# A change to a kernel

A Trainium2 kernel in raw Bass. Each change is traced through the code before it is run; then its result is given, and at the end why.

## The inputs

From the reference program:

~~~python
kernel_name = 'mk_recurrent_d2_jaxref_r8_415e50'
~~~

The reference program's inputs, by name, type and shape:

~~~text
L0_attn_x: float32 [8, 512, 128]
L0_attn_Wg: float32 [128, 128]
L0_attn_bg: float32 [128]
L0_attn_Wv: float32 [128, 128]
L0_attn_bv: float32 [128]
L0_attn_Wd: float32 [128, 128]
L0_attn_bd: float32 [128]
L0_ffn_macro_w: float32 [128, 4]
L0_ffn_micro_w: float32 [4, 128, 2]
L0_ffn_gate_w: float32 [8, 128, 256]
L0_ffn_up_w: float32 [8, 128, 256]
L0_ffn_down_w: float32 [8, 256, 128]
L1_attn_Wq: float32 [128, 128]
L1_attn_bq: float32 [128]
L1_attn_Wk: float32 [128, 128]
L1_attn_bk: float32 [128]
L1_attn_Wv: float32 [128, 128]
L1_attn_bv: float32 [128]
L1_attn_Wo: float32 [128, 128]
L1_attn_bo: float32 [128]
L1_ffn_gate_w: float32 [8, 128]
L1_ffn_w1: float32 [8, 128, 128]
L1_ffn_w2: float32 [8, 128, 128]
L1_ffn_w3: float32 [8, 128, 128]
L1_ffn_w1s: float32 [1, 128, 128]
L1_ffn_w2s: float32 [1, 128, 128]
L1_ffn_w3s: float32 [1, 128, 128]
~~~

## The kernel

This version passes the check below. Parts that the changes do not touch are left out, as marked.

~~~python
import math
from contextlib import ExitStack
import concourse.bass as bass
from concourse import mybir
ALU = mybir.AluOpType
ACT = mybir.ActivationFunctionType
AX_X = mybir.AxisListType.X
F32 = mybir.dt.float32
I32 = mybir.dt.int32
U32 = mybir.dt.uint32
F32R = mybir.dt.float32r
P = 128
SEQS = 8
TPS = 4
SEQ = TPS * P
TILES = SEQS * TPS
HALVES = 2
HT = TILES // HALVES
HSEQ = SEQS // HALVES
# ... lines 20 to 35 left out
FT1 = TOPK1 * HT + E1 - 1
QUAD = 4
QUADS = -(-FT1 // QUAD)
# ... lines 39 to 45 stand in the diff
MAGIC = float(1 << 23)
C_ID, C_LOWER, C_CAUSAL, C_ONES = (i * P for i in range(4))
C_FALL = C_CAUSAL + SEQ
# ... lines 49 to 54 left out
):
    ctx = ExitStack()
    with ctx:
        def sb(name, shape, dt=F32):
            return ctx.enter_context(nc.sbuf_tensor(name, shape, dt))
        def sem(name):
            return ctx.enter_context(nc.semaphore(name))
# ... lines 62 to 66 left out
        out_t = out.rearrange("b (t p) d -> b p t d", p=P)
# ... lines 68 to 71 left out
        ps = ctx.enter_context(nc.psum_tensor("ps", [P, 8, 512], F32))
# ... lines 73 to 81 left out
        a1w = sb("a1w", [P, 3 * P])
        a1b = sb("a1b", [P, 3])
        a1bn = sb("a1bn", [P, 2])
        a1b1 = sb("a1b1", [P, 2])
# ... lines 86 to 106 left out
            new = [sb(*b) for b in last]
            return old + (new[:-1] if short > 0 else new)
        xa = sb("xa", [P, TILES, P])
# ... lines 110 to 116 stand in the diff
        sT = sb("sT", [P, TILES, P])
        xn1T = sT[:, :, :].rearrange("p t d -> p (t d)")
        ya = xnT[:, :].rearrange("p (t d) -> p t d", d=P)
# ... lines 120 to 141 left out
        tg, tv, e_qk, gy = in_one_place(
# ... lines 143 to 150 left out
        mv1 = sb("mv1", [P, 2, TPS, 2])
        var1 = sb("var1", [P, 2, TPS])
        rstd1 = sb("rstd1", [P, 2, TPS])
        vo = sb("vo", [P, 2, TPS, P + 1])
        lg = sb("lg", [P, HALVES, HT, E1])
        e1 = sb("e1", [P, HT, E1])
        ahead = sb("ahead", [P, 2 * TPS, E1, E1])
# ... lines 158 to 161 left out
        den = sb("den", [P, TPS])
# ... lines 163 to 187 left out
        sorted1_sb = (sorted1_sb0, sorted1_sb1)
        xnb = (xnb0, sT[:, 0:HT, :])
        lgT, td, scan, rows1_0 = in_one_place(
            [[("lgT", [NR, 2, SEQ], F32), ("td", [P, 2, SEQ], F32), ("scan", [P, 2, SEQ], F32)]],
            [("rows1_0", [P, 24, P], F32)])
        LEFT = TILES - HT - GROUPS + 1
        def row1(h, t, pick_k):
            if h > 0:
                return rows1_1[:, TOPK1 * t + pick_k, :]
            if pick_k > 0:
                return rows1_0[:, t, :]
            return sorted_sb[:, SORTED + t, 0:P] if t < LEFT else rows1_0[:, HT + t - LEFT, :]
        names = """dummy_set warm consts_in attn0_in attn1_in experts0_in down0_in experts1_in zeroed zeroed1 zero_tile pool_const
            chain vars rstds normed turned xnT_ready routed lgT_ready lg_turned scored rows_ready
# ... lines 202 to 208 stand in the diff
            r_turned r_xT r_gu r_sg r_h r_hturned r_hT r_down r_y
            o_sum o_silu o_xo""".split()
        s = {n: sem(n) for n in names}
        x_in = [sem(f"x_in{q}") for q in range(SEQS)]
# ... lines 213 to 219 stand in the diff
        gathered1 = [sem(f"gathered1_{q}") for q in range(SEQS)]
        def wait(eng, name, value):
            if not (isinstance(value, int) and value <= 0):
                eng.wait_ge(s[name] if isinstance(name, str) else name, value)
        FREE = 16
        scattered = [sem(f"scattered{h}") for h in range(HALVES)]
        def seq_of(tiles, q):
# ... lines 227 to 232 stand in the diff
            return slice(CHUNK * c, min(CHUNK * (c + 1), FT1))
        def picks(k):
            h, j = divmod(k, HSEQ)
# ... lines 236 to 238 left out
        def _(sp):
            for q in range(SEQS):
                sp.dma_start(xa[:, TPS * q:TPS * (q + 1), :], x_t[q]).then_inc(x_in[q], 16)
                if q == 0:
                    sp.dma_start(cst[:, :], consts).then_inc(s["consts_in"], 16)
                    sp.dma_start(r0[:, :], router0).then_inc(s["consts_in"], 16)
            sp.dma_start(a0w[:, :], attn0_w).then_inc(s["attn0_in"], 16)
            sp.dma_start(a0b[:, :], attn0_b).then_inc(s["attn0_in"], 16)
            sp.wait_ge(s["zero_tile"], 1)
            sp.dma_start(sorted_rows.rearrange("(p n r) c -> p n (r c)", p=P, r=2),
                         zero_rows[:, :].unsqueeze(1).broadcast_to([P, SORTED // 2, 2 * ROW])).then_inc(s["zeroed"], 16)
            for to, src in ((a1w, attn1_w), (a1b, attn1_b), (wo, wo1), (bo, bo1)):
                sp.dma_start(to[:, :], src).then_inc(s["attn1_in"], 16)
            sp.dma_start(w0_raw[:, :], gate_up0).then_inc(s["experts0_in"], 16)
            sp.dma_start(w0d[:, :], down0).then_inc(s["down0_in"], 16)
            sp.dma_start(vg_w[:, P:P + E1], w13[:, (2 * E1 + 2) * P:]).then_inc(s["experts1_in"], 16)
# ... lines 255 to 259 left out
            sp.dma_start(w13_shared[:, :], w13[:, W13:W13 + 2 * P]).then_inc(s["experts1_in"], 16)
            sp.dma_start(w2s[:, :], w2).then_inc(s["experts1_in"], 16)
            for h in range(HALVES):
                sp.wait_ge(scattered[h], 16 * HT)
                n = slice(FT * h, FT * (h + 1))
                sp.dma_start(sorted_sb[:, n, :], rows_t[:, n, :]).then_inc(sorted_in[h], 16)
            sp.dma_start(sorted1_rows.rearrange("(p n r) c -> p n (r c)", p=P, r=2),
                         zero_rows[:, 0:2 * P].unsqueeze(1).broadcast_to([P, HALVES * FT1 // 2, 2 * P])).then_inc(s["zeroed1"], 16)
            for h in range(HALVES):
                sp.wait_ge(s["f_y"], FT * (h + 1))
                n = slice(FT * h, FT * (h + 1))
                sp.dma_start(y_t[:, n, :], sorted_sb[:, n, 0:P]).then_inc(y_stored[h], 16)
            sp.wait_ge(y_stored[1], 16)
            for h in range(HALVES):
                sp.wait_ge(scattered1[h], 16 * TOPK1 * HT)
                for c in range(CHUNKS):
                    n = chunk_tiles(c)
                    sp.dma_start(sorted1_sb[h][:, n, :],
                                 rows1_t[:, FT1 * h + n.start:FT1 * h + n.stop, :]).then_inc(sorted1_in[h][c], 16)
                for c in range(CHUNKS):
                    n = chunk_tiles(c)
                    sp.wait_ge(s["r_y"], QUADS * h + 2 * (c + 1))
                    sp.dma_start(y1_t[:, FT1 * h + n.start:FT1 * h + n.stop, :],
# ... lines 283 to 290 stand in the diff
        @block.gpsimd
        def _(pool):
            pool.memset(minus_half[:, :], -0.5).then_inc(s["pool_const"], 1)
            pool.memset(zero_rows[:, :], 0.0).then_inc(s["zero_tile"], 1)
            pool.memset(vo[:, :, :, P:P + 1], 1.0).then_inc(s["pool_const"], 1)
            pool.wait_ge(s["pool_const"], 2)
            for q in range(SEQS):
# ... lines 298 to 309 left out
            for g in range(GROUPS):
                pool.wait_ge(s["w0_rounded"], g + 1)
                c = slice(2 * GU0 * g, 2 * GU0 * (g + 1))
                pool.tensor_tensor(w0_rest[:, c], w0_raw[:, c], w0_round[:, c].bitcast(F32),
                                   ALU.subtract).then_inc(s["w0_split"], 1)
            def row_at_hand(n, par):
                wait(pool, "f_turned", n - 1)
                wait(pool, "f_w", n - 1)
# ... lines 318 to 324 left out
            pool.wait_ge(s["slots_ready"], HALVES)
            pool.wait_ge(s["rows_ready"], SEQS)
# ... lines 327 to 333 left out
            def gather(b):
                pool.wait_ge(y_stored[b // HSEQ], 16)
                for t in range(TPS * b, TPS * (b + 1)):
                    pool.indirect_dma_start(
                        ya[:, t, :], None, sorted_y[0:FT * P * (b // HSEQ + 1)],
                        bass.IndirectOffsetOnAxis(ap=slot[:, t:t + 1], axis=0)).then_inc(gathered[b], 16)
            def rstd_of(k):
                pool.wait_ge(s["c_var"], k + 1)
                pool.tensor_tensor(rstd1[:, k % 2, :], var1[:, k % 2, :], minus_half[:, 0:TPS],
                                   ALU.pow).then_inc(s["c_rstd"], 1)
            def scatter1(h, t, pick_k):
                pool.indirect_dma_start(
                    sorted1_rows, bass.IndirectOffsetOnAxis(ap=slot1[:, h, pick_k, t:t + 1], axis=0),
                    row1(h, t, pick_k), None).then_inc(scattered1[h], 16)
            def gather1(k, pick_k):
                h, j = divmod(k, HSEQ)
                for t in range(TPS):
                    pool.indirect_dma_start(
# ... lines 352 to 365 stand in the diff
            gather(7)
            pool.wait_ge(s["zeroed1"], 16)
            pool.wait_ge(s["slots1_ready"], 1)
            for j in range(HSEQ):
                pool.wait_ge(s["c_rows"], j + 1)
                for t in range(TPS * j, TPS * (j + 1)):
                    for pick_k in range(TOPK1):
                        scatter1(0, t, pick_k)
                    if t % 3 == 2 and t < 3 * HSEQ:
                        rstd_of(HSEQ + t // 3)
            pool.wait_ge(s["slots1_ready"], 2)
            for j in range(HSEQ):
                pool.wait_ge(s["c_rows"], HSEQ + j + 1)
# ... lines 379 to 387 left out
        def _(act):
            act.wait_ge(s["dummy_set"], 1)
            nc.scalar.activation(dummy[:, 1:2], dummy[:, 0:1], ACT.Silu).then_inc(s["warm"], 1)
            def xnT_out(h, j):
                act.wait_ge(s["turned"], HSEQ * h + j + 1)
                q = HSEQ * h + j
                nc.scalar.copy(xnT[:, q * SEQ:(q + 1) * SEQ], ps[:, j, :]).then_inc(s["xnT_ready"], 1)
# ... lines 395 to 415 left out
            def rec_tanh(q, par):
                act.wait_ge(s["rec_mm"], q + 1)
                wait(act, "rec_scan", q - 1)
# ... lines 419 to 422 left out
            def rec_out(q, par):
                act.wait_ge(s["rec_turned"], q + 1)
                nc.scalar.copy(seq_of(sT, q), ps[:, 6 + par, :].rearrange("p (t d) -> p t d", d=P)).then_inc(s["rec_out"], 1)
# ... lines 426 to 440 left out
            act.wait_ge(s["rows_ready"], SEQS)
# ... lines 442 to 446 left out
            def gate_silu(n, par):
                act.wait_ge(s["f_gate"], n + 1)
                wait(act, "f_h", n - 1)
# ... lines 450 to 464 left out
            def late_slot(n):
# ... lines 466 to 468 left out
                if n - 1 < SPLIT:
                    h0T_out(n - 1, 1 - n % 2)
                else:
                    h0T_late(n - 1)
                if n - 2 >= SPLIT:
# ... lines 474 to 480 stand in the diff
                act.wait_ge(s["c_turned"], k + 1)
                nc.scalar.copy(xn1T[:, SEQ * k:SEQ * (k + 1)], ps[:, 5, :]).then_inc(s["c_xT"], 1)
            def softmax_exp(h):
                act.wait_ge(s["c_lgm"], 2 * (h + 1))
                wait(act, "c_score", h)
                nc.scalar.activation(e1[:, :, :], lg[:, h, :, :], ACT.Exp).then_inc(s["c_exp"], 1)
            def scaled_rows(k):
                h, j = divmod(k, HSEQ)
                act.wait_ge(s["c_score"], h + 1)
                for t in range(TPS * j, TPS * (j + 1)):
                    nc.scalar.activation(row1(h, t, 1), row1(h, t, 0), ACT.Copy, scale=score[:, 1, t:t + 1])
                for t in range(TPS * j, TPS * (j + 1)):
                    last = nc.scalar.activation(row1(h, t, 0), row1(h, t, 0), ACT.Copy, scale=score[:, 0, t:t + 1])
                last.then_inc(s["c_rows"], 1)
            def qk_relu(k):
# ... lines 496 to 502 stand in the diff
                nc.scalar.activation(e_qk[:, :, :], e_qk[:, :, :], ACT.Exp, scale=-1.0).then_inc(s["c_expq"], 1)
            def shared_silu(k):
                act.wait_ge(s["c_sgate"], k + 1)
                wait(act, "c_hsh", k)
                nc.scalar.activation(hs[:, 0, :], ps[:, 3, :], ACT.Silu).then_inc(s["c_sgs"], 1)
            def shared_out(k):
                act.wait_ge(s["c_sy"], k + 1)
                nc.scalar.copy(seq_of(sT, k), ps[:, 3, :].rearrange("p (t d) -> p t d", d=P)).then_inc(s["c_ysh"], 1)
            sxT_out(0, 0)
            rec_out(SEQS - 2, 0)
            rec_out(SEQS - 1, 1)
            experts0_slot(0, 0, before=0)
            experts0_slot(1, 1)
            with act.Fori(1, SPLIT // 2 - 1) as i:
                experts0_slot(2 * i, 0)
# ... lines 518 to 563 stand in the diff
                w = P * len(quad_tiles(n % QUADS))
                nc.scalar.copy(xsT[:, n % 2, 0:w], ps[:, 6, 0:w]).then_inc(s["r_xT"], 1)
            def routed_silu(n):
# ... lines 567 to 573 stand in the diff
                act.wait_ge(s["r_hturned"], n + 1)
                wait(act, "r_down", n - 1)
                w = P * len(quad_tiles(n % QUADS))
                nc.scalar.copy(hrT[:, n % 2, 0:w], ps[:, 5, 0:w]).then_inc(s["r_hT"], 1)
            for h in range(HALVES):
                n0, n1 = QUADS * h, QUADS * (h + 1)
# ... lines 580 to 587 left out
            def final_silu(k):
                act.wait_ge(s["o_sum"], 2 * (k + 1))
# ... lines 590 to 600 stand in the diff
        def _(pe):
            pe.wait_ge(s["consts_in"], 32)
# ... lines 603 to 607 left out
            def route(h, j):
# ... lines 609 to 612 left out
                pe.matmul(ps[0:NR, 4 + j % 2, :], r0[:, :], xnT[:, q * SEQ:(q + 1) * SEQ],
# ... lines 614 to 646 left out
            def rec_project(q, par):
                wait(pe, "rec_act", q - 1)
# ... lines 649 to 659 left out
            pe.wait_ge(s["scored"], HALVES)
            pe.wait_ge(s["attn1_in"], 16 * 4)
            pe.wait_ge(s["bias1_ready"], 1)
# ... lines 663 to 670 left out
            pe.wait_ge(s["tot_out"], HALVES)
# ... lines 672 to 678 left out
            pe.wait_ge(s["group_ready"], HALVES)
# ... lines 680 to 702 left out
            def down(n, par):
                g = group_of(behind[par])
                pe.wait_ge(s["f_hTs"], n + 1)
                wait(pe, "f_y", n)
# ... lines 707 to 745 left out
            def turn_xn1(k):
                pe.wait_ge(s["c_xn"], k + 1)
                wait(pe, "c_lg", k)
                h, j = divmod(k, HSEQ)
                if h > 0:
                    pe.wait_ge(s["tot1_out"], h)
                for t in range(TPS):
                    last = pe.transpose(ps[:, 5, t * P:(t + 1) * P], row1(h, TPS * j + t, 0), ident)
                last.then_inc(s["c_turned"], 1)
            def logits(k):
                pe.wait_ge(s["c_xT"], k + 1)
                for t in range(TPS):
                    last = pe.matmul(ps[:, 5, t * E1:(t + 1) * E1], xn1T[:, SEQ * k + t * P:SEQ * k + (t + 1) * P],
                                     vg_w[:, P:P + E1], start=True, stop=True)
                last.then_inc(s["c_logit"], 1)
            def place1(h):
                pe.wait_ge(s["counted1"], h + 1)
                pe.wait_ge(s["c_lg"], HSEQ * (h + 1))
                pe.matmul(ps[:, 5, 0:E1], lower, cum1[:, :, HT - 1], start=True, stop=True)
                pe.matmul(ps[:, 5, E1:2 * E1], ones, cum1[:, :, HT - 1], start=True, stop=True).then_inc(s["placed1"], 1)
            pe.reg_load(at_hand[0], group[0:1, 0:1])
            pe.wait_ge(s["rec_out"], FREE + SEQS - 2)
            turn_rows(0, 0)
            rec_turn(SEQS - 2, 0)
            pe.wait_ge(s["rec_act"], SEQS)
            gate(0, 0)
            rec_turn(SEQS - 1, 1)
# ... lines 773 to 775 left out
            pe.wait_ge(s["rec_out"], FREE + SEQS)
            turn_rows(1, 1)
            experts0_slot(1, 1, before=1)
            with pe.Fori(1, SPLIT // 2 - 1) as i:
                experts0_slot(2 * i, 0)
                experts0_slot(2 * i + 1, 1)
            pe.wait_ge(sorted_in[1], 16)
            for n in range(SPLIT - 2, SORTED):
# ... lines 784 to 803 stand in the diff
                last.then_inc(s["c_v"], 1)
            def shared_in(k):
                xT = xn1T[:, SEQ * k:SEQ * (k + 1)]
# ... lines 807 to 827 stand in the diff
                pe.wait_ge(s["c_hsh"], k + 1)
                for t in range(TPS):
# ... lines 830 to 865 stand in the diff
                if q % 2 == 0:
                    pe.wait_ge(sorted1_in[h][q // 2], 16)
                wait(pe, "r_xT", n)
# ... lines 869 to 871 left out
            def gate_up(n):
                h, q = divmod(n, QUADS)
# ... lines 874 to 884 stand in the diff
                pe.wait_ge(s["r_h"], n + 1)
                wait(pe, "r_hT", n)
                for i, t in enumerate(quad_tiles(n % QUADS)):
                    last = pe.transpose(ps[:, 5, i * P:(i + 1) * P], hr[:, n % 2, i * P:(i + 1) * P], ident)
                last.then_inc(s["r_hturned"], 1)
            def routed_down(n):
                pe.wait_ge(s["r_hT"], n + 1)
                wait(pe, "r_y", n)
                for i, t in enumerate(quad_tiles(n % QUADS)):
                    e = pe.snap(of_tile[n % 3][i], min_val=0, max_val=(E1 - 1) * P)
                    last = pe.matmul(ps[:, 7, i * P:(i + 1) * P], hrT[:, n % 2, i * P:(i + 1) * P],
# ... lines 896 to 901 stand in the diff
                pe.wait_ge(s["experts_ready"], h + 1)
                turn_sorted(n0)
# ... lines 904 to 910 left out
                        turn_hidden(n - 1)
                routed_down(n1 - 2)
# ... lines 913 to 924 stand in the diff
            def link(ins):
                chain[0] += 1
# ... lines 927 to 930 left out
            def stats(q):
                tiles = range(TPS * q, TPS * (q + 1))
                dve.wait_ge(x_in[q], 16)
                for t in tiles:
                    last = nc.vector.bn_stats(st[:, t, :], xa[:, t, :])
# ... lines 936 to 1013 left out
            nc.vector.tensor_scalar(a0bh[:, :], a0b[:, :], 0.5, None, ALU.mult).then_inc(s["bias0_ready"], 1)
# ... lines 1015 to 1017 left out
            nc.vector.tensor_scalar(bv_cols[:, :], ones, a1b[:, 2:3], None, ALU.mult).then_inc(s["bias1_ready"], 1)
            def rec_scan(q, par):
                dve.wait_ge(s["rec_act"], q + 1)
                nc.vector.tensor_scalar(td[:, par, :], td[:, par, :], 0.499, 0.5, ALU.mult, ALU.add).then_inc(s["rec_x"], 1)
                nc.vector.scalar_tensor_tensor(tg[:, par, :], tg[:, par, :], 1.0, tv[:, par, :],
                                               ALU.add, ALU.mult).then_inc(s["rec_x"], 1)
                dve.wait_ge(s["rec_x"], 2 * q + 2)
                wait(dve, "rec_turned", q - 1)
                nc.vector.tensor_tensor_scan(scan[:, par, :], td[:, par, :], tg[:, par, :], 0.0,
                                             ALU.mult, ALU.add).then_inc(s["rec_scan"], 1)
# ... lines 1028 to 1041 left out
            def weights(n, par):
                dve.wait_ge(s["f_row"], n + 1)
                wait(dve, "f_h", n - 1)
                nc.vector.tensor_copy(sw[:, par, :], srow[:, par, P:ROW]).then_inc(s["f_w"], 1)
            def rest_of_rows(n, par):
                dve.wait_ge(s["f_xT"], n + 1)
                nc.vector.tensor_tensor(sx_rest[:, par, :], ps[:, 7, 0:P], sx_round[:, par, :].bitcast(F32),
                                        ALU.subtract).then_inc(s["f_xr"], 1)
            def hidden(n, par):
                dve.wait_ge(s["f_sg"], n + 1)
                wait(dve, "f_hT", n - 1)
# ... lines 1053 to 1069 left out
            def hidden_late(n):
                par = n % 2
                dve.wait_ge(s["f_sg"], n + 1)
                wait(dve, "f_hT", n - 1)
# ... lines 1074 to 1079 left out
            def late_slot(n):
                par = n % 2
                if n + 1 < SPLIT:
# ... lines 1083 to 1085 left out
                if n - 2 < SPLIT:
                    result(n - 2)
                if n < SPLIT:
                    hidden(n, par)
                else:
                    hidden_late(n)
# ... lines 1092 to 1097 stand in the diff
                    last = nc.vector.bn_stats(st1[:, k % 2, t, :], xa[:, TPS * k + t, :])
                link(last)
                for t in range(TPS):
                    last = nc.vector.bn_aggr(mv1[:, k % 2, t, :], st1[:, k % 2, t, :])
                link(last)
                nc.vector.tensor_scalar(var1[:, k % 2, :], mv1[:, k % 2, :, 1], LN_EPS, None, ALU.add).then_inc(s["c_var"], 1)
            def normalised(k):
                h, j = divmod(k, HSEQ)
                dve.wait_ge(s["c_rstd"], k + 1)
                for t in range(TPS):
                    last = nc.vector.tensor_scalar(row1(h, TPS * j + t, 0), xa[:, TPS * k + t, :], mv1[:, k % 2, t, 0:1],
                                                   rstd1[:, k % 2, t:t + 1], ALU.subtract, ALU.mult)
                last.then_inc(s["c_xn"], 1)
            def logits_out(k):
                h, j = divmod(k, HSEQ)
                dve.wait_ge(s["c_logit"], k + 1)
                nc.vector.tensor_copy(lg[:, h, TPS * j:TPS * (j + 1), :],
                                      ps[:, 5, 0:TPS * E1].rearrange("p (t e) -> p t e", e=E1)).then_inc(s["c_lg"], 1)
            def ranks(p):
                h, j = divmod(p, 2)
                n = 2 * TPS
                part = slice(n * j, n * (j + 1))
                lp = lg[:, h, part, :]
                dve.wait_ge(s["c_lg"], 2 * (p + 1))
                link(nc.vector.tensor_reduce(rm[:, :], lp, AX_X, ALU.max))
                nc.vector.tensor_tensor(lp, lp, rm[:, :].unsqueeze(2).broadcast_to([P, n, E1]),
                                        ALU.subtract).then_inc(s["c_lgm"], 1)
                pairs = [P, n, E1, E1]
                dve.wait_ge(s["c_lgm"], p + 1)
                link(nc.vector.tensor_tensor(ahead[:, :, :, :], lp.unsqueeze(2).broadcast_to(pairs),
                                             lp.unsqueeze(3).broadcast_to(pairs), ALU.subtract))
                flat = ahead[:, :, :, :].rearrange("p t e o -> p t (e o)")
                before = cst[:, C_BEFORE:CONSTS].unsqueeze(1).broadcast_to([P, n, E1 * E1])
                link(nc.vector.tensor_tensor(flat, flat, before, ALU.is_gt))
                link(nc.vector.tensor_reduce(rank[:, :, :], ahead[:, :, :, :], AX_X, ALU.add))
                nc.vector.tensor_scalar(sel1[:, part, :], rank[:, :, :], float(TOPK1), None, ALU.is_lt)
                for pick_k in range(TOPK1):
                    last = nc.vector.tensor_scalar(oh1[:, pick_k, part, :], rank[:, :, :], float(pick_k), None, ALU.is_equal)
                link(last)
# ... lines 1137 to 1142 left out
            def scores_of(h):
                dve.wait_ge(s["c_exp"], h + 1)
                wait(dve, "c_rows", HSEQ * h)
# ... lines 1146 to 1151 left out
                nc.vector.tensor_tensor(score[:, :, :], score[:, :, :], rs[:, :].unsqueeze(1).broadcast_to([P, TOPK1, HT]),
                                        ALU.mult).then_inc(s["c_score"], 1)
# ... lines 1154 to 1156 left out
            def slots1(h):
# ... lines 1158 to 1163 left out
                link(nc.vector.scalar_tensor_tensor(base1[:, :], base1[:, :], float(P), tot1[:, 0:E1], ALU.mult, ALU.add))
                link(nc.vector.tensor_scalar(base1[:, :], base1[:, :], float(h * FT1 * P - 1), None, ALU.add))
                link(nc.vector.tensor_tensor(where1[:, :, :], cum1[:, :, :],
                                             base1[:, :].unsqueeze(2).broadcast_to([P, E1, HT]), ALU.add))
                link(nc.vector.tensor_tensor(
                    found1[:, :, :, :], oh1[:, :, :, :],
                    where1[:, :, :].rearrange("p e t -> p t e").unsqueeze(1).broadcast_to([P, TOPK1, HT, E1]), ALU.mult))
                link(nc.vector.tensor_reduce(slot1_f[:, :, :], found1[:, :, :, :], AX_X, ALU.add))
                nc.vector.tensor_copy(slot1[:, h, :, :], slot1_f[:, :, :]).then_inc(s["slots1_ready"], 1)
                if h == 0:
                    link(nc.vector.tensor_tensor_scan(tile1[:, :], ones[0:1, 0:FT1], ones[0:1, 0:FT1], -1.0, ALU.mult, ALU.add))
                link(nc.vector.tensor_tensor(past1[:, :, :], tile1[:, :].unsqueeze(2).broadcast_to([1, FT1, E1 - 1]),
                                             ends1[0:1, 0:E1 - 1].unsqueeze(1).broadcast_to([1, FT1, E1 - 1]), ALU.is_ge))
# ... lines 1177 to 1183 stand in the diff
                nc.vector.tensor_tensor(vo[:, k % 2, :, 0:P], ps[:, 2, :].rearrange("p (t c) -> p t c", c=P),
                                        bv_wo[:, :].unsqueeze(1).broadcast_to([P, TPS, P]), ALU.add).then_inc(s["c_vo"], 1)
# ... lines 1186 to 1192 stand in the diff
                dve.wait_ge(s["c_sup"], k + 1)
# ... lines 1194 to 1221 stand in the diff
            def routed_out(n):
                h, q = divmod(n, QUADS)
                dve.wait_ge(s["r_down"], n + 1)
                tiles = quad_tiles(q)
                nc.vector.tensor_copy(sorted1_sb[h][:, tiles.start:tiles.stop, :],
                                      ps[:, 7, 0:P * len(tiles)].rearrange("p (t c) -> p t c", c=P)).then_inc(s["r_y"], 1)
            def total(k):
                dve.wait_ge(gathered1[k], 16 * TPS * TOPK1)
                dve.wait_ge(s["c_ysh"], k + 1)
                sums = fy[:, 2 * TPS * (k % 2):2 * TPS * (k % 2) + TPS, :]
                nc.vector.tensor_tensor(sums, seq_of(sT, k), picks(k)[:, 0], ALU.add).then_inc(s["o_sum"], 1)
                dve.wait_ge(s["o_sum"], 2 * k + 1)
                nc.vector.tensor_tensor(sums, sums, picks(k)[:, 1], ALU.add).then_inc(s["o_sum"], 1)
            def result1(k):
# ... lines 1236 to 1243 stand in the diff
            experts0_slot(0, 0, before=0)
            experts0_slot(1, 1, before=1)
            with dve.Fori(1, SPLIT // 2 - 1) as i:
                experts0_slot(2 * i, 0)
                experts0_slot(2 * i + 1, 1)
# ... lines 1249 to 1306 stand in the diff
                    routed_hidden(n)
                    if n > n0 + 1:
# ... lines 1309 to 1322 stand in the diff
                    result1(k - 1)
            result1(SEQS - 1)
# ... lines 1325 to 1374 left out
~~~

## The check

Each version is built for the chip and then run in the instruction-level simulator with its race detector on. The run must end, and the outputs must be finite and agree with the reference within bounds. A version can fail by a data race, a semaphore race, a deadlock, NaN or inf, wrong values, a read of memory that it has not written, or a refusal by the build. The simulator fills memory that was never written with NaN and refuses most reads of bytes that still belong to an earlier tile.

## Change 1, to the kernel above

~~~diff
--- before.py
+++ after.py
@@ -39,7 +39,8 @@
 CHUNK = 2 * QUAD
 CHUNKS = -(-FT1 // CHUNK)
 SPLIT = 20
-FRONT_AT = 26
+GATED_AT = (25, 27, 29, 31)
+TURNED_AT = (28, 30, 32, 34)
 LN_EPS = 1e-5
 TOPK_EPS = 1e-9
 ATT_EPS = 1e-6
@@ -110,7 +111,7 @@
         xnT = sb("xnT", [P, SEQS * SEQ])
         sorted_sb, sorted1_sb0, xo = in_one_place(
             [[("sorted_sb", [P, FT + TILES, ROW], F32)]],
-            [("sorted1_sb0", [P, FT1, P], F32), ("xo", [P, SEQ], F32)])
+            [("sorted1_sb0", [P, FT1, P], F32), ("xo", [P, 2, SEQ], F32)])
         rows = sorted_sb[:, FT:FT + TILES, :]
         slot = sb("slot", [P, TILES], U32)
         group = sb("group", [1, SORTED], I32)
@@ -202,7 +203,7 @@
             counted placed tot_out slots_ready group_ready bias0_ready bias1_ready
             rec_mm rec_act rec_x rec_scan rec_turned rec_out fused fused_out
             w0_rounded w0_split f_row f_turned f_w f_xT f_xr f_gate f_up f_sg f_h f_hT f_hTs f_down f_y
-            c_gy c_var c_rstd c_xn c_turned c_xT c_logit c_lg c_lgm c_exp c_score c_rows
+            c_gy c_var c_rstd c_xnp c_xn c_turned c_xT c_logit c_lg c_lgm c_exp c_score c_rows
             c_q c_k c_relu c_expq c_qkT c_v c_vo
             c_a c_at c_num c_s1 c_sgate c_sup c_sgs c_hsh c_sy c_ysh
             counted1 placed1 tot1_out slots1_ready experts_ready
@@ -213,7 +214,7 @@
         sorted_in = [sem(f"sorted_in{h}") for h in range(HALVES)]
         y_stored = [sem(f"y_stored{h}") for h in range(HALVES)]
         gathered = [sem(f"gathered{q}") for q in range(SEQS)]
-        o_stored = sem("o_stored")
+        o_stored = [sem(f"o_stored{par}") for par in range(2)]
         scattered1 = [sem(f"scattered1_{h}") for h in range(HALVES)]
         sorted1_in = [[sem(f"sorted1_in{h}_{c}") for c in range(CHUNKS)] for h in range(HALVES)]
         y1_stored = [sem(f"y1_stored{h}") for h in range(HALVES)]
@@ -227,6 +228,8 @@
             return tiles[:, bass.ds(q * TPS, TPS), :]
         def tile_at(tiles, n):
             return tiles[:, bass.ds(n, 1), :].rearrange("p o c -> p (o c)")
+        AT_BANK = (0, 6)
+        GU_BANK = (3, 0)
         def quad_tiles(q):
             return range(QUAD * q, min(QUAD * (q + 1), FT1))
         def chunk_tiles(c):
@@ -283,8 +286,9 @@
                                  sorted1_sb[h][:, n, :]).then_inc(y1_stored[h], 16)
             for k in range(SEQS):
                 sp.wait_ge(s["o_xo"], k + 1)
-                sp.dma_start(out_t[k], xo[:, :].rearrange("p (t d) -> p t d", d=P)).then_inc(o_stored, 16)
-            sp.wait_ge(o_stored, 16 * SEQS)
+                sp.dma_start(out_t[k], xo[:, k % 2, :].rearrange("p (t d) -> p t d", d=P)).then_inc(o_stored[k % 2], 16)
+            for par in range(2):
+                sp.wait_ge(o_stored[par], 16 * SEQS // 2)
             for h in range(HALVES):
                 sp.wait_ge(y_stored[h], 16)
                 sp.wait_ge(y1_stored[h], 16 * CHUNKS)
@@ -352,14 +356,21 @@
                         picks(k)[:, pick_k, t, :], None, sorted1_y[0:FT1 * P * (h + 1)],
                         bass.IndirectOffsetOnAxis(ap=slot1[:, h, pick_k, TPS * j + t:TPS * j + t + 1], axis=0),
                     ).then_inc(gathered1[k], 16)
+            def normalised(k):
+                rstd_of(k)
+                pool.wait_ge(s["c_rstd"], k + 1)
+                for t in range(TPS):
+                    last = pool.tensor_scalar(row1(0, TPS * k + t, 0), xa[:, TPS * k + t, :], mv1[:, k % 2, t, 0:1],
+                                              rstd1[:, k % 2, t:t + 1], ALU.subtract, ALU.mult)
+                last.then_inc(s["c_xn"], 1)
             gather(0)
             gather(1)
-            rstd_of(0)
             gather(2)
-            rstd_of(1)
+            normalised(0)
             gather(3)
-            rstd_of(2)
-            rstd_of(3)
+            normalised(1)
+            normalised(2)
+            normalised(3)
             gather(4)
             gather(5)
             gather(6)
@@ -474,7 +485,7 @@
                     result_late(n - 2)
             def gy_silu(k):
                 act.wait_ge(gathered[k], 16 * TPS)
-                wait(act, "c_xn", k - 1)
+                wait(act, "c_var", k - 1)
                 nc.scalar.activation(gy[:, k % 2, :].rearrange("p (t d) -> p t d", d=P), seq_of(ya, k),
                                      ACT.Silu).then_inc(s["c_gy"], 1)
             def xn1T_out(k):
@@ -496,7 +507,7 @@
                 for i, name in enumerate(("c_q", "c_k")):
                     act.wait_ge(s[name], k + 1)
                     wait(act, "c_qkT", 2 * k)
-                    nc.scalar.activation(e_qk[:, i, :], ps[:, i, :], ACT.Relu, bias=a1bn[:, i:i + 1],
+                    nc.scalar.activation(e_qk[:, i, :], ps[:, AT_BANK[k % 2] + i, :], ACT.Relu, bias=a1bn[:, i:i + 1],
                                          scale=-1.0).then_inc(s["c_relu"], 1)
             def qk_exp(k):
                 act.wait_ge(s["c_relu"], 2 * (k + 1))
@@ -518,46 +529,37 @@
                 experts0_slot(2 * i + 1, 1)
             for n in range(SPLIT - 2, SORTED):
                 late_slot(n)
-                k, step = divmod(n - FRONT_AT, 2)
-                if step == 0 and -1 <= k < HSEQ - 1:
-                    if k < 0:
-                        act.wait_ge(s["bias1_ready"], 1)
-                    gy_silu(k + 1)
-                if step == 0 and 1 <= k <= HSEQ:
-                    xn1T_out(k - 1)
+                if n == SPLIT:
+                    act.wait_ge(s["bias1_ready"], 1)
+                for k in range(HSEQ):
+                    if n == GATED_AT[k] - 1:
+                        gy_silu(k)
+                    if n == TURNED_AT[k]:
+                        xn1T_out(k)
             h0T_late(SORTED - 1)
             result_late(SORTED - 2)
             result_late(SORTED - 1)
             softmax_exp(0)
             for k in range(HSEQ):
                 scaled_rows(k)
-            qk_relu(0)
-            qk_exp(0)
-            shared_silu(0)
-            shared_out(0)
-            qk_relu(1)
-            qk_exp(1)
-            shared_silu(1)
-            gy_silu(4)
-            gy_silu(5)
-            shared_out(1)
-            qk_relu(2)
-            qk_exp(2)
-            shared_silu(2)
-            xn1T_out(4)
-            gy_silu(6)
-            shared_out(2)
-            xn1T_out(5)
-            qk_relu(3)
-            qk_exp(3)
-            shared_silu(3)
-            gy_silu(7)
-            xn1T_out(6)
-            shared_out(3)
-            xn1T_out(7)
+            def attention_step(k):
+                if k is not None:
+                    qk_relu(k)
+                    qk_exp(k)
+                    shared_silu(k)
+                    shared_out(k)
+            attention_step(0)
+            attention_step(1)
+            for k in range(HSEQ, SEQS):
+                gy_silu(k)
+                if k > HSEQ:
+                    xn1T_out(k - 1)
+            xn1T_out(SEQS - 1)
             softmax_exp(1)
+            attention_step(2)
             for k in range(HSEQ, SEQS):
                 scaled_rows(k)
+            attention_step(3)
             def xsT_out(n):
                 act.wait_ge(s["r_turned"], n + 1)
                 wait(act, "r_gu", n - 1)
@@ -567,7 +569,7 @@
                 act.wait_ge(s["r_gu"], n + 1)
                 wait(act, "r_h", n - 1)
                 m = len(quad_tiles(n % QUADS))
-                both = ps[:, 3:5, :].rearrange("p b (t c) -> p (b t) c", c=2 * P)
+                both = ps[:, GU_BANK[n % 2]:GU_BANK[n % 2] + 2, :].rearrange("p b (t c) -> p (b t) c", c=2 * P)
                 nc.scalar.activation(sgr[:, n % 2, 0:m * P].rearrange("p (t c) -> p t c", c=P), both[:, 0:m, 0:P],
                                      ACT.Silu).then_inc(s["r_sg"], 1)
             def hrT_out(n):
@@ -590,11 +592,10 @@
                 nc.scalar.activation(fy[:, 2 * TPS * (k % 2) + TPS:2 * TPS * (k % 2) + 2 * TPS, :],
                                      fy[:, 2 * TPS * (k % 2):2 * TPS * (k % 2) + TPS, :], ACT.Silu).then_inc(s["o_silu"], 1)
             for k in range(HSEQ, SEQS):
-                qk_relu(k)
-                qk_exp(k)
-                shared_silu(k)
-                shared_out(k)
-                final_silu(k - HSEQ)
+                attention_step(k)
+                if k > HSEQ:
+                    final_silu(k - HSEQ - 1)
+            final_silu(HSEQ - 1)
             for k in range(HSEQ, SEQS):
                 final_silu(k)
         @block.tensor
@@ -784,20 +785,22 @@
                 if n == SPLIT:
                     pe.wait_ge(s["experts1_in"], 16 * 7)
                 late_slot(n)
-                k, step = divmod(n - FRONT_AT - 2, 2)
-                if step == 0 and 0 <= k < HSEQ:
-                    turn_xn1(k)
-                if step == 1 and 0 <= k < HSEQ:
-                    logits(k)
+                for k in range(HSEQ):
+                    if n == TURNED_AT[k]:
+                        turn_xn1(k)
+                    if n == TURNED_AT[k] + 1:
+                        logits(k)
             down(SORTED - 2, 0)
             turn_h0_late(SORTED - 1)
             down(SORTED - 1, 1)
             pe.wait_ge(s["f_y"], SORTED)
             def attention_in(k):
-                wait(pe, "c_s1", k)
+                bank = AT_BANK[k % 2]
+                wait(pe, "c_s1", k - 1)
+                wait(pe, "c_at", TPS * k)
                 xT = xn1T[:, SEQ * k:SEQ * (k + 1)]
-                pe.matmul(ps[:, 0, :], a1w[:, 0:P], xT, start=True, stop=True).then_inc(s["c_q"], 1)
-                pe.matmul(ps[:, 1, :], a1w[:, P:2 * P], xT, start=True, stop=True).then_inc(s["c_k"], 1)
+                pe.matmul(ps[:, bank, :], a1w[:, 0:P], xT, start=True, stop=True).then_inc(s["c_q"], 1)
+                pe.matmul(ps[:, bank + 1, :], a1w[:, P:2 * P], xT, start=True, stop=True).then_inc(s["c_k"], 1)
                 for t in range(TPS):
                     last = pe.matmul(ps[:, 2, t * P:(t + 1) * P], xT[:, t * P:(t + 1) * P], vg_w[:, 0:P],
                                      start=True, stop=True)
@@ -807,21 +810,22 @@
                 wait(pe, "c_ysh", k)
                 pe.matmul(ps[:, 3, :], w13_shared[:, 0:P], xT, start=True, stop=True).then_inc(s["c_sgate"], 1)
                 pe.matmul(ps[:, 4, :], w13_shared[:, P:2 * P], xT, start=True, stop=True).then_inc(s["c_sup"], 1)
-            SCORE_BANK = (0, 1, 2, 2)
             SCORE_AT = (0, 0, 0, 2 * P)
-            def scores(k):
+            def scores(k, ahead=True):
                 pe.wait_ge(s["c_qkT"], 2 * (k + 1))
-                pe.wait_ge(s["c_vo"], k + 1)
                 for sr in range(TPS):
+                    if sr == 2:
+                        pe.wait_ge(s["c_vo"], k + 1 + ahead)
                     o = SCORE_AT[sr]
-                    pe.matmul(ps[:, SCORE_BANK[sr], o:o + SEQ - sr * P], kT[:, sr * P:(sr + 1) * P], qT[:, sr * P:SEQ],
+                    bank = AT_BANK[k % 2] + sr if sr < 2 else 2
+                    pe.matmul(ps[:, bank, o:o + SEQ - sr * P], kT[:, sr * P:(sr + 1) * P], qT[:, sr * P:SEQ],
                               start=True, stop=True).then_inc(s["c_a"], 1)
             def attend(k):
                 pe.wait_ge(s["c_at"], TPS * (k + 1))
                 for c in range(TPS):
                     o = (c % 2) * (P + 1)
                     for sr in range(c + 1):
-                        last = pe.matmul(ps[:, c // 2, o:o + P + 1], at[:, sr, c * P:(c + 1) * P], vo[:, k % 2, sr, :],
+                        last = pe.matmul(ps[:, AT_BANK[k % 2] + c // 2, o:o + P + 1], at[:, sr, c * P:(c + 1) * P], vo[:, k % 2, sr, :],
                                          start=(sr == 0), stop=(sr == c))
                 last.then_inc(s["c_num"], 1)
             def shared_down(k):
@@ -830,36 +834,29 @@
                     last = pe.matmul(ps[:, 3, t * P:(t + 1) * P], hs[:, 1, t * P:(t + 1) * P], w2s[:, E1 * P:(E1 + 1) * P],
                                      start=True, stop=True)
                 last.then_inc(s["c_sy"], 1)
-            attention_in(0)
-            shared_in(0)
+            def attention_start(k):
+                attention_in(k)
+                shared_in(k)
+                shared_down(k)
+            def attention_step(k):
+                attention_in(k + 1)
+                scores(k)
+                shared_in(k + 1)
+                attend(k)
+                shared_down(k + 1)
+            attention_start(0)
             place1(0)
-            scores(0)
-            shared_down(0)
-            attend(0)
-            attention_in(1)
-            shared_in(1)
-            scores(1)
-            shared_down(1)
+            attention_step(0)
+            scores(1, ahead=False)
             attend(1)
-            attention_in(2)
-            shared_in(2)
-            turn_xn1(4)
-            scores(2)
-            logits(4)
-            shared_down(2)
-            turn_xn1(5)
-            attend(2)
-            logits(5)
-            attention_in(3)
-            shared_in(3)
-            turn_xn1(6)
-            scores(3)
-            logits(6)
-            shared_down(3)
-            turn_xn1(7)
+            for k in range(HSEQ, SEQS):
+                turn_xn1(k)
+                logits(k)
+            attention_start(2)
+            place1(1)
+            attention_step(2)
+            scores(3, ahead=False)
             attend(3)
-            logits(7)
-            place1(1)
             of_tile = [[pe.alloc_register(f"expert{i}_{t}") for t in range(QUAD)] for i in range(3)]
             def turn_sorted(n):
                 h, q = divmod(n, QUADS)
@@ -874,11 +871,11 @@
                 for i, t in enumerate(quad_tiles(q)):
                     pe.reg_load(of_tile[n % 3][i], expert[0:1, FT1 * h + t:FT1 * h + t + 1])
                 pe.wait_ge(s["r_xT"], n + 1)
-                wait(pe, "r_h", n)
+                wait(pe, "r_h", n - 1)
                 for i, t in enumerate(quad_tiles(q)):
                     e = pe.snap(of_tile[n % 3][i], min_val=0, max_val=(E1 - 1) * P)
                     o = (i % 2) * 2 * P
-                    last = pe.matmul(ps[:, 3 + i // 2, o:o + 2 * P], xsT[:, n % 2, i * P:(i + 1) * P],
+                    last = pe.matmul(ps[:, GU_BANK[n % 2] + i // 2, o:o + 2 * P], xsT[:, n % 2, i * P:(i + 1) * P],
                                      w13_sb[:, bass.ds(e * 2, 2 * P)], start=True, stop=True)
                 last.then_inc(s["r_gu"], 1)
             def turn_hidden(n):
@@ -896,6 +893,7 @@
                                      w2s[:, bass.ds(e, P)], start=True, stop=True)
                 last.then_inc(s["r_down"], 1)
             pe.wait_ge(s["c_ysh"], HSEQ)
+            pe.wait_ge(s["c_s1"], HSEQ)
             pe.wait_ge(s["tot1_out"], HALVES)
             for h in range(HALVES):
                 n0, n1 = QUADS * h, QUADS * (h + 1)
@@ -913,12 +911,13 @@
                 turn_hidden(n1 - 1)
                 routed_down(n1 - 1)
             pe.wait_ge(s["r_h"], HALVES * QUADS)
-            for k in range(HSEQ, SEQS):
-                attention_in(k)
-                shared_in(k)
-                scores(k)
-                shared_down(k)
-                attend(k)
+            pe.wait_ge(s["r_y"], HALVES * QUADS)
+            attention_start(4)
+            attention_step(4)
+            attention_step(5)
+            attention_step(6)
+            scores(7, ahead=False)
+            attend(7)
         @block.vector
         def _(dve):
             chain = [0]
@@ -1092,6 +1091,7 @@
             def gated(k):
                 dve.wait_ge(s["c_gy"], k + 1)
                 g3 = gy[:, k % 2, :].rearrange("p (t d) -> p t d", d=P)
+                wait(dve, "c_xn", k - 1)
                 link(nc.vector.tensor_tensor(g3, g3, seq_of(sT, k), ALU.mult))
                 link(nc.vector.scalar_tensor_tensor(seq_of(xa, k), g3, 0.5, seq_of(xa, k), ALU.mult, ALU.add))
                 for t in range(TPS):
@@ -1177,7 +1177,6 @@
                 link(nc.vector.tensor_reduce(expert_f[:, :], past1[:, :, :], AX_X, ALU.add))
                 link(nc.vector.tensor_scalar(expert_f[:, :], expert_f[:, :], float(P), None, ALU.mult))
                 nc.vector.tensor_copy(expert[:, FT1 * h:FT1 * (h + 1)], expert_f[:, :]).then_inc(s["experts_ready"], 1)
-            SCORE_BANK = (0, 1, 2, 2)
             SCORE_AT = (0, 0, 0, 2 * P)
             def values_out(k):
                 dve.wait_ge(s["c_v"], k + 1)
@@ -1186,7 +1185,7 @@
             def queries_keys(k):
                 dve.wait_ge(s["c_expq"], k + 1)
                 for i, to in enumerate((qT, kT)):
-                    nc.vector.scalar_tensor_tensor(to[:, :], ps[:, i, :], a1b1[:, i:i + 1], e_qk[:, i, :],
+                    nc.vector.scalar_tensor_tensor(to[:, :], ps[:, AT_BANK[k % 2] + i, :], a1b1[:, i:i + 1], e_qk[:, i, :],
                                                    ALU.add, ALU.max).then_inc(s["c_qkT"], 1)
             def shared_hidden(k):
                 dve.wait_ge(s["c_sgs"], k + 1)
@@ -1194,28 +1193,29 @@
                 nc.vector.tensor_tensor(hs[:, 1, :], hs[:, 0, :], ps[:, 4, :], ALU.mult).then_inc(s["c_hsh"], 1)
             def masked(k):
                 for sr in range(TPS):
-                    dve.wait_ge(s["c_a"], TPS * k + max(sr + 1, TPS if SCORE_BANK[sr] == 2 else 0))
+                    dve.wait_ge(s["c_a"], TPS * k + (sr + 1 if sr < 2 else TPS))
                     w, o = SEQ - sr * P, SCORE_AT[sr]
-                    nc.vector.tensor_tensor(at[:, sr, sr * P:SEQ], ps[:, SCORE_BANK[sr], o:o + w],
+                    bank = AT_BANK[k % 2] + sr if sr < 2 else 2
+                    nc.vector.tensor_tensor(at[:, sr, sr * P:SEQ], ps[:, bank, o:o + w],
                                             cst[:, C_CAUSAL:C_CAUSAL + w], ALU.mult).then_inc(s["c_at"], 1)
             def attention(k):
                 dve.wait_ge(s["c_num"], k + 1)
                 for i in range(2):
                     last = nc.vector.tensor_scalar(den[:, 2 * i:2 * i + 2],
-                                                   ps[:, i, 0:2 * (P + 1)].rearrange("p (t c) -> p t c", c=P + 1)[:, :, P],
+                                                   ps[:, AT_BANK[k % 2] + i, 0:2 * (P + 1)].rearrange("p (t c) -> p t c", c=P + 1)[:, :, P],
                                                    ATT_EPS, None, ALU.add)
                 link(last)
                 link(nc.vector.reciprocal(den[:, :], den[:, :]))
                 for c in range(TPS):
                     o = (c % 2) * (P + 1)
-                    last = nc.vector.scalar_tensor_tensor(ya[:, TPS * k + c, :], ps[:, c // 2, o:o + P], den[:, c:c + 1],
+                    last = nc.vector.scalar_tensor_tensor(ya[:, TPS * k + c, :], ps[:, AT_BANK[k % 2] + c // 2, o:o + P], den[:, c:c + 1],
                                                           bo[:, :], ALU.mult, ALU.add)
                 last.then_inc(s["c_s1"], 1)
             def routed_hidden(n):
                 dve.wait_ge(s["r_sg"], n + 1)
                 wait(dve, "r_hturned", n - 1)
                 m = len(quad_tiles(n % QUADS))
-                both = ps[:, 3:5, :].rearrange("p b (t c) -> p (b t) c", c=2 * P)
+                both = ps[:, GU_BANK[n % 2]:GU_BANK[n % 2] + 2, :].rearrange("p b (t c) -> p (b t) c", c=2 * P)
                 nc.vector.tensor_tensor(hr[:, n % 2, 0:m * P].rearrange("p (t c) -> p t c", c=P),
                                         sgr[:, n % 2, 0:m * P].rearrange("p (t c) -> p t c", c=P), both[:, 0:m, P:2 * P],
                                         ALU.mult).then_inc(s["r_h"], 1)
@@ -1236,8 +1236,8 @@
                 dve.wait_ge(s["o_silu"], k + 1)
                 g3 = fy[:, 2 * TPS * (k % 2) + TPS:2 * TPS * (k % 2) + 2 * TPS, :]
                 link(nc.vector.tensor_tensor(g3, g3, seq_of(ya, k), ALU.mult))
-                wait(dve, o_stored, 16 * k)
-                nc.vector.tensor_tensor(xo[:, :].rearrange("p (t d) -> p t d", d=P), g3, seq_of(xa, k),
+                wait(dve, o_stored[k % 2], 16 * (k // 2))
+                nc.vector.tensor_tensor(xo[:, k % 2, :].rearrange("p (t d) -> p t d", d=P), g3, seq_of(xa, k),
                                         ALU.add).then_inc(s["o_xo"], 1)
             weights(0, 0)
             rest_of_rows(0, 0)
@@ -1249,58 +1249,46 @@
             dve.wait_ge(sorted_in[1], 16)
             for n in range(SPLIT - 2, SORTED):
                 late_slot(n)
-                k, step = divmod(n - FRONT_AT, 2)
-                if step == 0 and 0 <= k < HSEQ:
-                    gated(k)
-                if step == 1 and 0 <= k < HSEQ:
-                    normalised(k)
-                if step == 0 and 2 <= k < HSEQ + 2:
-                    logits_out(k - 2)
-                if k == 4 and step == 1:
+                for k in range(HSEQ):
+                    if n == GATED_AT[k]:
+                        gated(k)
+                    if n == TURNED_AT[k] + 2:
+                        logits_out(k)
+                if n == TURNED_AT[1] + 3:
                     ranks(0)
             ranks(1)
             counts1(0)
             scores_of(0)
             totals1(0)
             slots1(0)
-            values_out(0)
-            queries_keys(0)
-            shared_hidden(0)
-            masked(0)
-            attention(0)
-            values_out(1)
-            queries_keys(1)
-            shared_hidden(1)
+            def attention_start(k):
+                values_out(k)
+                queries_keys(k)
+                shared_hidden(k)
+            def attention_step(k):
+                values_out(k + 1)
+                masked(k)
+                queries_keys(k + 1)
+                shared_hidden(k + 1)
+                attention(k)
+            attention_start(0)
+            attention_step(0)
             masked(1)
-            gated(4)
             attention(1)
-            gated(5)
-            normalised(4)
-            values_out(2)
-            queries_keys(2)
-            shared_hidden(2)
-            normalised(5)
-            masked(2)
-            logits_out(4)
-            gated(6)
-            attention(2)
-            logits_out(5)
-            ranks(2)
-            normalised(6)
-            gated(7)
-            values_out(3)
-            queries_keys(3)
-            shared_hidden(3)
-            normalised(7)
-            masked(3)
-            logits_out(6)
-            attention(3)
-            logits_out(7)
-            ranks(3)
+            for k in range(HSEQ, SEQS):
+                gated(k)
+                normalised(k)
+                logits_out(k)
+                if k % 2:
+                    ranks(k // 2)
             counts1(1)
             scores_of(1)
             totals1(1)
             slots1(1)
+            attention_start(2)
+            attention_step(2)
+            masked(3)
+            attention(3)
             for h in range(HALVES):
                 n0, n1 = QUADS * h, QUADS * (h + 1)
                 for n in range(n0, n1):
@@ -1309,14 +1297,17 @@
                         routed_out(n - 2)
                 routed_out(n1 - 2)
                 routed_out(n1 - 1)
-            for k in range(HSEQ, SEQS):
-                values_out(k)
-                queries_keys(k)
-                shared_hidden(k)
-                masked(k)
+            attention_start(4)
+            for k in range(HSEQ, SEQS - 1):
+                attention_step(k)
                 total(k - HSEQ)
-                attention(k)
-                result1(k - HSEQ)
+                if k > HSEQ:
+                    result1(k - HSEQ - 1)
+            masked(7)
+            result1(2)
+            total(3)
+            attention(7)
+            result1(3)
             for k in range(HSEQ, SEQS):
                 total(k)
                 if k > HSEQ:
~~~

### Trace

1. Hunks in order.
 - Constants: `FRONT_AT` becomes `GATED_AT` (25, 27, 29, 31) and `TURNED_AT` (28, 30, 32, 34).
 - `xo` gains a parity slot, inside the bytes of `sorted_sb`.
 - New semaphore `c_xnp`; `o_stored` becomes two semaphores.
 - `AT_BANK = (0, 6)` and `GU_BANK = (3, 0)` choose PSUM banks by parity.
 - SP: the final stores use `xo[:, k % 2, :]` and `o_stored[k % 2]`.
 - Pool: `normalised(0..3)` now runs here, writing `row1(0, ...)` and incrementing `c_xn`.
 - ACT: `gy_silu` waits on `c_var`; the late slots and attention calls are reordered; `routed_silu` uses `GU_BANK`.
 - PE: late slots, `attention_in`, `scores`, `attend`, new `attention_start` and `attention_step`, moved `place1`, `gate_up` banks, new waits on `c_s1` and `r_y`.
 - DVE: `gated` waits on `c_xn`; bank indices; reordered late slots, attention, second-half front and tail; `result1` with parity.

2. Pool `normalised(k)`, k = 0..3. It reads `xa`, `mv1[:, k % 2]` and `rstd1[:, k % 2]`, all SBUF, and writes SBUF, so GpSimd touches no PSUM. Does `mv1` have a writer ordered before it? `gated(k)` links `bn_aggr` and then increments `c_var`; `rstd_of(k)` waits `c_var >= k + 1`, then Pool waits `c_rstd >= k + 1`. That also covers a Pool result read by Pool, which the Trainium skill's GPSIMD page says needs a wait where cores differ. The overwrite by `gated(k + 2)` waits `c_xn >= k + 1` through `wait(dve, "c_xn", k - 1)`. It closes.

3. `row1(0, t, 0)` lies in `sorted_sb[:, SORTED + t]` or `rows1_0`, old bytes of the scattered rows and of `lgT`/`td`/`scan`. Could Pool write before the scatter DMAs have read the rows? `c_var` comes from DVE after `dve.wait_ge(sorted_in[1], 16)`, and SP issues that load only after `sp.wait_ge(scattered[h], 16 * HT)`. For rows the order holds. `td` and `scan` were finished in the recurrence, before DVE reached its late slots through PE's expert work.

4. `c_xn` now has two incrementing engines. Could DVE's increment for k = 4 arrive among Pool's four? DVE reaches it after `logits_out(3)`, which needs `logits(3)`, behind `turn_xn1(3)` with `c_xn >= 4`. The increments are ordered.

5. Late slots. DVE at n = 25 runs `gated(0)`, which needs `gy_silu(0)` from ACT at n = 24. At n = 28 ACT runs `xn1T_out(0)` first (k = 0 in the loop) and then `gy_silu(2)`. Is there a circle? `xn1T_out(0)` needs `turn_xn1(0)` at PE slot 28, which needs `c_xn >= 1` from Pool, which needs `gated(0)` at DVE slot 25. `gated(2)` at DVE slot 29 needs `gy_silu(2)` and `c_xn >= 1`. At n = 30 `xn1T_out(1)` needs `turn_xn1(1)`, which needs `c_lg >= 1` from DVE slot 30, already past `gated(2)`. `gated(3)` at 31 uses `gy_silu(3)` from ACT slot 30. `ranks(0)` at 33 follows `logits_out(1)` at 32. No circle among the printed waits.

6. `gy` reuse: `gy_silu(k)` waits `c_var >= k - 1`, so `gated(k - 2)` has passed its linked reads of `gy`. It closes.

7. First attention on PE: `attention_start(0)`, `place1(0)`, `attention_step(0)`. `attention_in(0)` has non-positive waits, so it writes banks 0, 1 and 2 after `f_y >= SORTED`. `shared_in(0)` writes banks 3 and 4. Then, still inside `attention_start(0)`, `shared_down(0)` begins with `pe.wait_ge(s["c_hsh"], k + 1)`, that is `c_hsh >= 1`. Only after this does `place1(0)` come, whose second matmul is `.then_inc(s["placed1"], 1)`.

8. Who raises `c_hsh`? Only DVE's `shared_hidden(k)`: `nc.vector.tensor_tensor(hs[:, 1, :], hs[:, 0, :], ps[:, 4, :], ALU.mult).then_inc(s["c_hsh"], 1)`. DVE order after the late slots is `ranks(1)`, `counts1(0)`, `scores_of(0)`, `totals1(0)`, `slots1(0)`, and only then `attention_start(0)` with `values_out(0)`, `queries_keys(0)`, `shared_hidden(0)`.

9. Can DVE pass `totals1(0)` and `slots1(0)` before PE runs `place1(0)`? The bodies of `totals1` (1154 to 1156) and the head of `slots1` (1158 to 1163) are left out. What is printed: `slots1` reads `tot1[:, 0:E1]`; sums over partitions are what `place1(h)` computes with `lower` and `ones` from `cum1` into `ps[:, 5, ...]`; `placed1` announces them and `tot1_out` their evacuation, on which PE waits in `turn_xn1` before reusing bank 5. VectorE has no cross-partition reduction path, as the Trainium skill's Vector page states, so `tot1` must come from that matmul. `totals1(0)` or `slots1(0)` therefore needs `placed1 >= 1`.

10. Resulting cycle: PE is held in `shared_down(0)` for `c_hsh >= 1`; DVE is held before `shared_hidden(0)` for `placed1 >= 1`; `place1(0)` is behind `shared_down(0)` on PE. Could another engine break it? ACT finishes `softmax_exp(0)` and `scaled_rows`, then runs `qk_relu(0)`, `qk_exp(0)` and `shared_silu(0)`, raising `c_sgs` to 1 and nothing on `c_hsh`. Pool is at the scatters behind `slots1_ready >= 1`. None helps. The older order had `attention_in(0)`, `shared_in(0)`, `place1(0)`, `scores(0)`, then `shared_down(0)`, so `place1` came before the `c_hsh` wait; the new `attention_start` folds `shared_down` in ahead of it.

11. The second half repeats it: PE runs `attention_start(2)` (with `shared_down(2)` waiting `c_hsh >= 3`) before `place1(1)`, while DVE has `totals1(1)` and `slots1(1)` before its `attention_start(2)`. It is not reached.

12. Bank rotation. `attention_in(1)` writes 6 and 7, bank 2 after `c_at >= 4 * 1`? For `attention_in(k)` the wait is `c_at >= TPS * k`, so `attention_in(1)` writes bank 2 only after DVE's `masked(0)` is complete, while PE issues it in `attention_step(0)` before `scores(0)`, which alone raises `c_a` for `masked(0)`. Does this block too? `wait(pe, "c_at", TPS * k)` for k = 1 needs 4, and `masked(0)` waits `c_a >= 1` from `scores(0)`, issued after `attention_in(1)`. The printed body puts this wait at the top of `attention_in`, so it is a second circle, wholly in printed lines: PE in `attention_in(1)` waits for `c_at >= 4`, DVE in `masked(0)` waits for `c_a >= 1`, and `scores(0)` stands behind `attention_in(1)`.

13. Checking step 12 for other increments of `c_at`: the only one is in `masked`, four per k, and DVE's `attention_step(0)` calls `values_out(1)` before `masked(0)`, which itself needs `c_v >= 2` from `attention_in(1)`. So DVE would stop at `values_out(1)` with `c_at` at 0. The circle holds even if step 10's left-out lines were otherwise.

14. Tail: `xo[:, k % 2]` is rewritten after `o_stored[k % 2] >= 16 * (k // 2)`; for k = 2 that is 16, the store of k = 0. Each semaphore totals 64, matching `16 * SEQS // 2`. `GU_BANK` reuse waits `r_h >= n - 1`, and banks 0 and 1 are free after `c_s1 >= HSEQ`. Both close.

15. Forecast: no race or illegal operand shows before the first attention, and `xo` grows only inside the space of `sorted_sb`. The first failure expected is PE stopped in `shared_down(0)` ahead of `place1(0)`, with the `c_at` wait of `attention_in(1)` a second, certain circle. Both are independent of timing, so the run should hang.

Verdict before the run: it deadlocks (chance of passing: 2 in 100).

### Result

The version deadlocked.

~~~text
DeadlockException: Deadlock detected!
simulate(): machine quiescent with 34 timeline(s) still parked — deadlock:
  core 0 I-1289: parked on SemWait { wait: SyncWait { sync_type: semaphore, id: 181, ant_name: Some("c_sy"), wait_mode: sem_ge_imm, wait_value: Some(1), wait_reg: None }, receive_overhead_ns: 8 }
  core 0 I-3539: parked on SemWait { wait: SyncWait { sync_type: semaphore, id: 180, ant_name: Some("c_hsh"), wait_mode: sem_ge_imm, wait_value: Some(1), wait_reg: None }, receive_overhead_ns: 29 }
  core 0 I-473: parked on SemWait { wait: SyncWait { sync_type: semaphore, id: 186, ant_name: Some("slots1_ready"), wait_mode: sem_ge_imm, wait_value: Some(1), wait_reg: None }, receive_overhead_ns: 8 }
  core 0 I-6173: parked on SemWait { wait: SyncWait { sync_type: semaphore, id: 184, ant_name: Some("placed1"), wait_mode: sem_ge_imm, wait_value: Some(1), wait_reg: None }, receive_overhead_ns: 7 }
[cut]
~~~

## Trying a fix

Steps 10 to 12 found it: I-3539 is PE on c_hsh 1, I-6173 DVE on placed1 1; ACT (c_sy) and Pool (slots1_ready) only follow. The second half repeats this, and attention_in's c_at count is one step too high. The message is cut.

~~~diff
--- before.py
+++ after.py
@@ -798,5 +798,5 @@
                 bank = AT_BANK[k % 2]
                 wait(pe, "c_s1", k - 1)
-                wait(pe, "c_at", TPS * k)
+                wait(pe, "c_at", TPS * (k - 1))
                 xT = xn1T[:, SEQ * k:SEQ * (k + 1)]
                 pe.matmul(ps[:, bank, :], a1w[:, 0:P], xT, start=True, stop=True).then_inc(s["c_q"], 1)
@@ -845,6 +845,6 @@
                 attend(k)
                 shared_down(k + 1)
+            place1(0)
             attention_start(0)
-            place1(0)
             attention_step(0)
             scores(1, ahead=False)
@@ -853,6 +853,6 @@
                 turn_xn1(k)
                 logits(k)
+            place1(1)
             attention_start(2)
-            place1(1)
             attention_step(2)
             scores(3, ahead=False)
~~~

place1 uses bank 5 and waits only for counted1 and c_lg, both raised before DVE needs placed1. Bank 2 last held scores(k - 2), which TPS * (k - 1) covers; at the starts of 2 and 4 attend has waited for more, and c_hsh orders the first values_out. Left-out overlays of rows and picks, whose users now run in another order, remain the risk. Chance of passing: 80 in 100.

The patched version passed the check.

The run confirms that the three edits together end the hang; no run tested one alone, and the patched version was not run on a chip. That `counted1` is raised before DVE waits for `placed1` rests on left-out lines; the passing run agrees with it. It cures both circles and keeps the banks by parity and the one-ahead steps. It gives up an overlap: `attention_in` and `shared_in` of k = 0 and 2 now stand behind `place1`'s waits for `counted1` and `c_lg`, though they need neither.

## Why change 1 failed

The rule comes from the code: each engine runs its waits in program order, so a wait met only by a later instruction of the same chain never ends.

The same rule decides the `c_at` circle, which the first run did not reach. Before the change, `attention_in(k)` waited `c_s1 >= k`, so `attention(k - 1)` was over and `scores(k - 1)` already issued. With the call moved one step ahead, the wait may count only increments that need nothing PE issues later; for `c_at` these end with those of `masked(k - 2)`.

A chip would hang too: the Trainium skill's page on hangs names unsatisfiable semaphore waits.

The trace in hindsight. Steps 7 to 10 decided the first stop; steps 12 and 13 hold by the printed code for the second circle.

Step 9 rested on left-out lines of `totals1` and `slots1`; the parked wait on `placed1 >= 1` confirms its inference. The repeat of step 11 and the circle of steps 12 and 13 were not reached by the failing run, so no run shows them alone; the patched version has neither. Step 3's claim that `td` and `scan` were finished leaned on partly left-out lines. The passing run found no race there.

To carry over. When calls on one engine are folded into a helper, list each wait inside it and check that its producer, up to the increment waited for, needs nothing, directly or through another engine, that the caller issues after that wait. When a step is pipelined one ahead, recompute the reuse waits for the new issue order.
